# A change to a kernel

A Trainium2 kernel in raw Bass. Each change is traced through the code before it is run; then its result is given, and at the end why.

## The inputs

From the reference program:

~~~python
kernel_name = 'mk_sandwich_d1_jaxref_r8_deb0f5'
_drawn_inputs = setup_inputs
def setup_inputs(seed: int=0):
    np.random.seed(seed)
    _w = jnp.asarray
    def _L0_attn_setup():
        import jax, jax.numpy as jnp
        import numpy as np
        B, S, H = (4, 512, 128)
        GAMMA = 0.96875
        def decay_mask(seq_len, gamma, dtype=jnp.float32):
            i = jnp.arange(seq_len)[:, None]
            j = jnp.arange(seq_len)[None, :]
            exp = (i - j).astype(dtype)
            return jnp.where(i >= j, jnp.power(jnp.asarray(gamma, dtype), exp), jnp.zeros((), dtype))
        key = jax.random.key(seed)
        ks = jax.random.split(key, 6)
        sc = 1.0 / np.sqrt(H)
        return {'x': jax.random.normal(ks[0], (B, S, H), dtype=jnp.float32), 'Wq': jax.random.normal(ks[1], (H, H), dtype=jnp.float32) * sc, 'bq': jax.random.normal(ks[2], (H,), dtype=jnp.float32) * 0.01, 'Wk': jax.random.normal(ks[3], (H, H), dtype=jnp.float32) * sc, 'bk': jax.random.normal(ks[4], (H,), dtype=jnp.float32) * 0.01, 'Wv': jax.random.normal(ks[5], (H, H), dtype=jnp.float32) * sc}
    _L0_attn_in = _L0_attn_setup()
    def _L0_ffn_setup():
        import jax, jax.numpy as jnp
        import numpy as np
        D_IN, D_HID = (128, 512)
        def _ternary(key, shape):
            return jax.random.randint(key, shape, -1, 2).astype(jnp.float32)
        def _tlin(x, w, s):
            return jnp.einsum('bsi,oi->bso', x, w) * s
        key = jax.random.key(seed)
        ks = jax.random.split(key, 12)
        inv = lambda fan: 1.0 / np.sqrt(fan).astype(np.float32)
        return {'x': jax.random.normal(ks[0], (4, 256, D_IN), dtype=jnp.float32), 'w1_w': _ternary(ks[1], (D_HID, D_IN)), 'w1_s': jax.random.uniform(ks[2], (D_HID,), dtype=jnp.float32) * inv(D_IN), 'w2_w': _ternary(ks[3], (D_HID, D_IN)), 'w2_s': jax.random.uniform(ks[4], (D_HID,), dtype=jnp.float32) * inv(D_IN), 'h1_w': _ternary(ks[5], (D_HID, D_HID)), 'h1_s': jax.random.uniform(ks[6], (D_HID,), dtype=jnp.float32) * inv(D_HID), 'h2_w': _ternary(ks[7], (D_HID, D_HID)), 'h2_s': jax.random.uniform(ks[8], (D_HID,), dtype=jnp.float32) * inv(D_HID), 'w3_w': _ternary(ks[9], (D_IN, D_HID)), 'w3_s': jax.random.uniform(ks[10], (D_IN,), dtype=jnp.float32) * inv(D_HID)}
    _L0_ffn_in = _L0_ffn_setup()
    _d = {'L0_attn_x': _L0_attn_in['x'], 'L0_attn_Wq': _L0_attn_in['Wq'], 'L0_attn_bq': _L0_attn_in['bq'], 'L0_attn_Wk': _L0_attn_in['Wk'], 'L0_attn_bk': _L0_attn_in['bk'], 'L0_attn_Wv': _L0_attn_in['Wv'], 'L0_ffn_w1_w': _L0_ffn_in['w1_w'], 'L0_ffn_w1_s': _L0_ffn_in['w1_s'], 'L0_ffn_w2_w': _L0_ffn_in['w2_w'], 'L0_ffn_w2_s': _L0_ffn_in['w2_s'], 'L0_ffn_h1_w': _L0_ffn_in['h1_w'], 'L0_ffn_h1_s': _L0_ffn_in['h1_s'], 'L0_ffn_h2_w': _L0_ffn_in['h2_w'], 'L0_ffn_h2_s': _L0_ffn_in['h2_s'], 'L0_ffn_w3_w': _L0_ffn_in['w3_w'], 'L0_ffn_w3_s': _L0_ffn_in['w3_s']}
    _x0 = _d['L0_attn_x']
    _d['L0_attn_x'] = jax.random.normal(jax.random.fold_in(jax.random.key(seed), 1), (8, 1024, 128), dtype=_x0.dtype)
    del _x0
    return _d
def setup_inputs(seed=0):
    import zlib
    import numpy as np
    out = dict(_drawn_inputs(seed))
    spreads = {}
    factors = {'L0_attn_bq': 6.818, 'L0_attn_bk': 8.0}
    for name, (base, spread) in spreads.items():
        noise = np.random.default_rng([zlib.crc32(name.encode()), seed]).standard_normal(out[name].shape)
        drawn = base * np.exp(spread * noise) if base else spread * noise
        out[name] = jnp.asarray(drawn.astype(out[name].dtype))
    for name, factor in factors.items():
        out[name] = (out[name] * factor).astype(out[name].dtype)
    return out
~~~

## The kernel

This version passes the check below. Parts that the changes do not touch are left out, as marked.

~~~python
from contextlib import ExitStack
import numpy as np
import concourse.bass as bass
from concourse import mybir
F32 = mybir.dt.float32
F32R = mybir.dt.float32r
I32 = mybir.dt.int32
ALU = mybir.AluOpType
ACT = mybir.ActivationFunctionType
P = 128
EPS = 1e-5
GAMMA = 0.96875
CHUNKS = 4
TOK = CHUNKS * P
C_IDENT, C_TRI, C_GS, C_IGS2, C_EPS2 = 0, P, 2 * P, 2 * P + 1, 2 * P + 2
C_COLS = 2 * P + 3
A_Q, A_K, A_V, A_BQ, A_BK = 0, P, 2 * P, 3 * P, 3 * P + 1
A_COLS = 3 * P + 2
def decay_tables():
    j = np.arange(P, dtype=np.float64)
    gs = GAMMA ** ((P - 1 - j) / 2)
    table = np.zeros((P, C_COLS), np.float64)
    table[:, C_IDENT:C_IDENT + P] = np.eye(P)
    table[:, C_TRI:C_TRI + P] = (j[:, None] <= j[None, :]) * GAMMA ** -float(P)
    table[:, C_GS] = gs
    table[:, C_IGS2] = gs ** -2.0
    table[:, C_EPS2] = EPS * (gs / GAMMA ** (j + 1)) ** 2
    return table.astype(np.float32)
def sandwich(nc, x_dram, table_dram, attn_w_dram, ffn_w_dram, scales_dram, out_dram, hidden):
    K = hidden // P
    TILES = x_dram.shape[0] // TOK
# ... lines 32 to 36 left out
    W_COLS = W_3 + K * P
    S_1, S_2, S_H1, S_H2, S_3 = 0, K, 2 * K, 3 * K, 4 * K
    S_COLS = 4 * K + 1
    PIECES = [(W_1, W_H1), (W_H1, W_H2), (W_H2, W_3), (W_3, W_COLS)]
    x_tiles = x_dram.rearrange("(t c p) h -> t p c h", c=CHUNKS, p=P)
    out_tiles = out_dram.rearrange("(t c p) h -> t p c h", c=CHUNKS, p=P)
    with ExitStack() as ctx:
        def sb(name, shape, dt=F32):
            return ctx.enter_context(nc.sbuf_tensor(name, shape, dt))
        def sem(name):
            return ctx.enter_context(nc.semaphore(name))
        def bank(name):
            return ctx.enter_context(nc.psum_tensor(name, [P, TOK], F32))
        def split(name, shape):
            return sb(name + "_hi", shape, F32R), sb(name + "_lo", shape, F32R)
        table = sb("table", [P, C_COLS])
        attn_w = sb("attn_w", [P, A_COLS])
        scales = sb("scales", [P, S_COLS])
        w_raw = sb("w_raw", [P, W_COLS])
        w_hi, w_lo = split("w", [P, W_COLS])
# ... lines 57 to 62 left out
        ones = sb("ones", [P, 1])
        half_s1 = sb("half_s1", [P, K])
        silu_s = sb("silu_s", [P, K])
        neg_half = sb("neg_half", [P, CHUNKS])
        wq_aug = sb("wq_aug", [P, P])
        wk_aug = sb("wk_aug", [P, P])
        wv_aug = sb("wv_aug", [P, P])
        a_hi, a_lo = split("a", [P, P])
        v_hi, v_lo = split("v", [P, P])
        x_in = [sb(f"x_in{b}", [P, CHUNKS, P]) for b in range(2)]
        xs = sb("xs", [P, CHUNKS, P])
        xs_hi, xs_lo = split("xs", [P, CHUNKS, P])
        xsT_hi, xsT_lo = split("xsT", [P, TOK])
        y_hi, y_lo = split("y", [P, TOK])
        state = [sb(f"state{b}", [P, CHUNKS, P]) for b in range(2)]
        state_hi, state_lo = split("state", [P, CHUNKS, P])
        scores = sb("scores", [P, TOK])
        scores_hi, scores_lo = split("scores", [P, TOK])
        r_hi, r_lo = split("r", [P, TOK])
        attn_n = sb("attn_n", [P, CHUNKS, P])
        x1 = [sb(f"x1_{b}", [P, CHUNKS, P]) for b in range(2)]
        x1_late = sb("x1_late", [P, CHUNKS, P])
        x2 = sb("x2", [P, CHUNKS, P])
        x2T_hi, x2T_lo = split("x2T", [P, TOK])
        tanh_z = [sb(f"tanh_z{i}", [P, TOK]) for i in range(2)]
        gate = [sb(f"gate{i}", [P, TOK]) for i in range(2)]
        h_a = [sb(f"h_a{i}", [P, TOK]) for i in range(2)]
        h_g = [sb(f"h_g{m}", [P, TOK]) for m in range(K)]
        ha_hi, ha_lo = split("ha", [P, K, TOK])
        hb_hi, hb_lo = split("hb", [P, K, TOK])
        hc_hi, hc_lo = split("hc", [P, K, TOK])
        ffnT = sb("ffnT", [P, TOK])
        ffn_n = sb("ffn_n", [P, CHUNKS, P])
        result = [sb(f"result{b}", [P, CHUNKS, P]) for b in range(2)]
        stats = sb("stats", [P, 4, CHUNKS, 6])
        mean_var = sb("mean_var", [P, 4, CHUNKS, 2])
        var_eps = sb("var_eps", [P, 4, CHUNKS])
        rstd = sb("rstd", [P, 4, CHUNKS])
        neg_mr = sb("neg_mr", [P, 4, CHUNKS])
        ps_att = [bank(f"ps_att{i}") for i in range(2)]
        ps_h = [bank(f"ps_h{i}") for i in range(2)]
        ps_z = [[bank(f"ps_z{p}{i}") for i in range(2)] for p in range(2)]
        table_in, attn_in, scales_in = sem("table_in"), sem("attn_in"), sem("scales_in")
        w_in = [sem(f"w_in{i}") for i in range(len(PIECES))]
        x_loaded = [sem(f"x_loaded{b}") for b in range(2)]
        stored = [sem(f"stored{b}") for b in range(2)]
        consts_done, aug_done, gs_done = sem("consts_done"), sem("aug_done"), sem("gs_done")
        av_ps, av_done = sem("av_ps"), sem("av_done")
        half_s1_done, silu_s_done = sem("half_s1_done"), sem("silu_s_done")
        lo_sums_done, lo_sum_done, flag_ps, flag_done = sem("lo_sums_done"), sem("lo_sum_done"), sem("flag_ps"), sem("flag_done")
        w_hi_done = sem("w_hi_done")
        w_lo_done = [sem(f"w_lo_done{i}") for i in range(len(PIECES))]
        ln_stats = [sem(f"ln{i}_stats") for i in range(4)]
        ln_rstd = [sem(f"ln{i}_rstd") for i in range(4)]
        ln_bias = {i: sem(f"ln{i}_bias") for i in (1, 3)}
        xs_done, xs_hi_done, xs_lo_done = sem("xs_done"), sem("xs_hi_done"), sem("xs_lo_done")
        xsT_done, xsT_hi_done, xsT_lo_done = sem("xsT_done"), sem("xsT_hi_done"), sem("xsT_lo_done")
        y_ps, y_hi_done, y_lo_done = sem("y_ps"), sem("y_hi_done"), sem("y_lo_done")
        outer_ps, state_done = sem("outer_ps"), sem("state_done")
        state_hi_done, state_lo_done = sem("state_hi_done"), sem("state_lo_done")
        scores_ps, scores_done = sem("scores_ps"), sem("scores_done")
        scores_hi_done, scores_lo_done = sem("scores_hi_done"), sem("scores_lo_done")
        r_ps, r_hi_done, r_lo_done = sem("r_ps"), sem("r_hi_done"), sem("r_lo_done")
        attn_ps, attn_n_done, x1_done, x1_late_done = sem("attn_ps"), sem("attn_n_done"), sem("x1_done"), sem("x1_late_done")
        x2_done, x2T_ps, x2T_hi_done, x2T_lo_done = sem("x2_done"), sem("x2T_ps"), sem("x2T_hi_done"), sem("x2T_lo_done")
        z_ps, tanh_done, gate_done, silu_done = sem("z_ps"), sem("tanh_done"), sem("gate_done"), sem("silu_done")
        ha_hi_done, ha_lo_done = sem("ha_hi_done"), sem("ha_lo_done")
        h1_ps, gelu1_done, hb_hi_done, hb_lo_done = sem("h1_ps"), sem("gelu1_done"), sem("hb_hi_done"), sem("hb_lo_done")
        h2_ps, gelu2_done, hc_hi_done, hc_lo_done = sem("h2_ps"), sem("gelu2_done"), sem("hc_hi_done"), sem("hc_lo_done")
        hb_lo_last, hc_lo_last = sem("hb_lo_last"), sem("hc_lo_last")
        w3_ps, ffnT_done, ffn_ps, ffn_n_done, result_done = sem("w3_ps"), sem("ffnT_done"), sem("ffn_ps"), sem("ffn_n_done"), sem("result_done")
        last_n_done, last_result_done = sem("last_n_done"), sem("last_result_done")
        pool_turns, dve_turns = sem("pool_turns"), sem("dve_turns")
        def after(tile):
            q, b = tile
            return (q, 1) if b == 0 else (q + 1, 0)
        def before(tile):
            q, b = tile
            return (q - 1, 1) if b == 0 else (q, 0)
        def count(tile, per=1, upto=None):
            q, b = tile
            return q * (2 * per) + (b * per + (per if upto is None else upto))
        LAST = (TILES // 2 - 1, 1)
        STEADY_BANKS = dict(x=ps_att[0], y=ps_att[0], outer=ps_att[1], scores=ps_att[1], r=ps_att[0], attn=ps_att[1])
        FIRST_BANKS = [dict(x=ps_att[0], y=ps_h[1], outer=ps_z[0][0], scores=ps_z[1][0], r=ps_att[0], attn=ps_att[1]),
                       dict(x=ps_h[0], y=ps_h[1], outer=ps_z[0][1], scores=ps_z[1][1], r=ps_h[0], attn=ps_att[1])]
        def count_chain(tile, upto=None):
            q, b = tile
            return q * (2 * CHUNKS - 1) + (b * CHUNKS + (CHUNKS - b if upto is None else upto))
        def is_number(tile, number):
            return isinstance(tile[0], int) and tile[0] * 2 + tile[1] == number
        def first_sequence(tile):
            return isinstance(tile[0], int) and tile[0] == 0
        def att_bank(tile, stage):
            return (FIRST_BANKS[tile[1]] if first_sequence(tile) else STEADY_BANKS)[stage]
        def low_done(layer, tile, m):
            by_pool, by_dve = (hb_lo_done, hb_lo_last) if layer == 1 else (hc_lo_done, hc_lo_last)
            return (by_dve, count(tile)) if m == K - 1 else (by_pool, count(tile, K - 1, m + 1))
        def wait(eng, semaphore, value):
            if not isinstance(value, int) or value > 0:
                eng.wait_ge(semaphore, value)
        def by_itself(eng, turns):
            eng.sem_inc(turns, 1)
        def steps(run_body, fori):
            run_body((0, 0))
            run_body((0, 1))
            with fori(1, TILES // 2 - 1) as q:
                run_body((q, 0))
                run_body((q, 1))
            run_body((TILES // 2 - 1, 0), attend=False)
            run_body((TILES // 2 - 1, 1), attend=False, gated=False)
        def chunk(c):
            return slice(c * P, (c + 1) * P)
        def flat(t):
            return t[:].rearrange("p c h -> p (c h)")
        def low_parts(i):
            return (PIECES[i][1] - PIECES[i][0]) // TOK
        def split_low(eng, ops, i, parts=None):
            eng.wait_ge(w_hi_done, i + 1)
            for part in range(low_parts(i)) if parts is None else parts:
                at = PIECES[i][0] + part * TOK
                ops.tensor_tensor(w_lo[:, at:at + TOK], w_raw[:, at:at + TOK], w_hi[:, at:at + TOK].bitcast(F32), ALU.subtract).then_inc(w_lo_done[i], 1)
        block = ctx.enter_context(nc.Block())
        @block.sync
        def _(sp):
            def load(tile, q):
                wait(sp, x1_done, count((q - 1, tile)))
                sp.dma_start(x_in[tile][:], x_tiles[q * 2 + tile]).then_inc(x_loaded[tile], 16)
            def store(b, q):
                wait(sp, result_done, count((q, b)))
                sp.dma_start(out_tiles[q * 2 + b], result[b][:]).then_inc(stored[b], 16)
            load(0, 0)
            sp.dma_start(attn_w[:], attn_w_dram).then_inc(attn_in, 16)
            load(1, 0)
            for i, (lo, hi) in enumerate(PIECES):
                sp.dma_start(w_raw[:, lo:hi], ffn_w_dram[:, lo:hi]).then_inc(w_in[i], 16)
            load(0, 1)
# ... lines 200 to 213 left out
            sp.wait_ge(stored[1], 16 * (TILES // 2 + 1))
        @block.gpsimd
        def _(pool):
            def inverse_root(tile, i):
                wait(pool, ln_stats[i], count(tile, 3))
                nc.gpsimd.tensor_tensor(rstd[:, i, :], var_eps[:, i, :], neg_half[:], ALU.pow).then_inc(ln_rstd[i], 1)
            def round_hi(out, in_, done):
                by_itself(pool, pool_turns)
                nc.gpsimd.tensor_scalar(out, in_, 1.0, 1.0, ALU.mult, ALU.mult).then_inc(done, 1)
            def xs_rounded(tile):
                wait(pool, xs_done, count(tile))
                wait(pool, r_ps, count(before(tile)))
                round_hi(flat(xs_hi), flat(xs), xs_hi_done)
            def state_rounded(tile):
                wait(pool, state_done, count_chain(tile))
                wait(pool, r_ps, count(before(tile)))
                round_hi(flat(state_hi), flat(state[tile[1]]), state_hi_done)
            def scores_rounded(tile):
                wait(pool, scores_done, count(tile))
                wait(pool, r_ps, count(before(tile)))
                round_hi(scores_hi[:], scores[:], scores_hi_done)
            def silu_rounded(tile, m):
                wait(pool, silu_done, count(tile, K, m + 1))
                wait(pool, h1_ps, count(before(tile), K))
                round_hi(ha_hi[:, m, :], h_a[m % 2][:], ha_hi_done)
            def gelu_low(tile, m, layer):
                hi, lo, hi_done, lo_done = ((hb_hi, hb_lo, hb_hi_done, hb_lo_done) if layer == 1
                                            else (hc_hi, hc_lo, hc_hi_done, hc_lo_done))
                wait(pool, hi_done, count(tile, K, m + 1))
                nc.gpsimd.tensor_tensor(lo[:, m, :], h_g[m][:], hi[:, m, :].bitcast(F32), ALU.subtract).then_inc(lo_done, 1)
            def residual1(tile):
                b = tile[1]
                wait(pool, attn_n_done, count(tile))
                wait(pool, x1_late_done, count((tile[0] - 1, b)))
                nc.gpsimd.tensor_tensor(x1[b][:], attn_n[:], x_in[b][:], ALU.add).then_inc(x1_done, 1)
            def keep_x1(tile):
                wait(pool, result_done, count(before(tile)))
                by_itself(pool, pool_turns)
                nc.gpsimd.tensor_scalar(flat(x1_late), flat(x1[tile[1]]), 1.0, 1.0, ALU.mult, ALU.mult).then_inc(x1_late_done, 1)
            def residual2(tile):
                q, b = tile
                wait(pool, ffn_n_done, count(tile))
                wait(pool, x1_late_done, count(tile))
                if not isinstance(q, int) or q > 0:
                    wait(pool, stored[b], q * 16)
                nc.gpsimd.tensor_tensor(result[b][:], ffn_n[:], x1_late[:], ALU.add).then_inc(result_done, 1)
            def body(tile, attend=True, gated=True):
                ahead2, ahead1 = (tile[0] + 1, tile[1]), after(tile)
                finish = not is_number(tile, 0)
                if attend:
                    inverse_root(ahead2, 0)
                if gated:
                    inverse_root(ahead1, 1)
                gelu_low(tile, 0, 1)
                if attend:
                    xs_rounded(ahead2)
                if gated:
                    residual1(ahead1)
                gelu_low(tile, 1, 1)
                if not gated:
                    inverse_root(before(tile), 3)
                gelu_low(tile, 2, 1)
                if gated:
                    inverse_root(ahead1, 2)
                    if finish:
                        inverse_root(before(tile), 3)
                gelu_low(tile, 0, 2)
                if attend:
                    state_rounded(ahead2)
                if attend:
                    scores_rounded(ahead2)
                gelu_low(tile, 1, 2)
                if gated:
                    silu_rounded(ahead1, 0)
                    silu_rounded(ahead1, 1)
                if attend:
                    if finish:
                        residual2(before(tile))
                    keep_x1(tile)
                    gelu_low(tile, 2, 2)
                    silu_rounded(ahead1, 2)
                    silu_rounded(ahead1, 3)
                elif gated:
                    residual2(before(tile))
                    silu_rounded(ahead1, 2)
                    silu_rounded(ahead1, 3)
                    gelu_low(tile, 2, 2)
                    keep_x1(tile)
                else:
                    gelu_low(tile, 2, 2)
                    residual2(before(tile))
                    keep_x1(tile)
            pool.wait_ge(consts_done, 1)
            t0, t1 = (0, 0), (0, 1)
            inverse_root(t0, 0)
            xs_rounded(t0)
            state_rounded(t0)
            scores_rounded(t0)
            inverse_root(t1, 0)
            split_low(pool, nc.gpsimd, 0)
            split_low(pool, nc.gpsimd, 1, (0,))
            xs_rounded(t1)
            split_low(pool, nc.gpsimd, 1, (1, 2, 3))
            inverse_root(t0, 1)
            state_rounded(t1)
            residual1(t0)
            scores_rounded(t1)
            inverse_root(t0, 2)
            for m in range(K):
                silu_rounded(t0, m)
            steps(body, pool.Fori)
            inverse_root(LAST, 3)
        @block.scalar
        def _(act):
            def xsT_rounded(tile):
                wait(act, xsT_done, count(tile))
                wait(act, scores_ps, count(before(tile)))
                nc.scalar.activation(xsT_hi[:], att_bank(tile, "x")[:], ACT.Copy).then_inc(xsT_hi_done, 1)
            def y_rounded(tile):
                wait(act, y_ps, count(tile))
                wait(act, r_ps, count(before(tile)))
                nc.scalar.activation(y_hi[:], att_bank(tile, "y")[:], ACT.Copy).then_inc(y_hi_done, 1)
            def r_rounded(tile):
                wait(act, r_ps, count(tile))
                wait(act, attn_ps, count(before(tile)))
                nc.scalar.activation(r_hi[:], att_bank(tile, "r")[:], ACT.Copy).then_inc(r_hi_done, 1)
            def x2T_rounded(tile):
                wait(act, x2T_ps, count(tile))
                wait(act, z_ps, count(before(tile), K))
                nc.scalar.activation(x2T_hi[:], ps_att[0][:], ACT.Copy).then_inc(x2T_hi_done, 1)
            def normalise(i, source, out, done):
                for c in range(CHUNKS):
                    last = nc.scalar.activation(out[:, c, :], source[:, chunk(c)], ACT.Identity,
                                                bias=neg_mr[:, i, c:c + 1], scale=rstd[:, i, c:c + 1])
                last.then_inc(done, 1)
            def attn_normed(tile):
                wait(act, ln_bias[1], count(tile))
                wait(act, x1_done, count(before(tile)))
                normalise(1, att_bank(tile, "attn"), attn_n, attn_n_done)
            def ffn_scaled(tile):
                wait(act, w3_ps, count(tile))
                wait(act, ffn_ps, count(before(tile)))
                nc.scalar.activation(ffnT[:], ps_z[0][1][:], ACT.Identity, scale=scales[:, S_3:S_3 + 1]).then_inc(ffnT_done, 1)
            def ffn_normed(tile):
                wait(act, ln_bias[3], count(tile))
                wait(act, result_done, count(before(tile)))
                normalise(3, ps_z[0][0], ffn_n, ffn_n_done)
            def tanh_half(tile, m):
                wait(act, z_ps, count(tile, K, m + 1))
                wait(act, gate_done, count(tile, K, m - 1))
                nc.scalar.activation(tanh_z[m % 2][:], ps_z[m % 2][0][:], ACT.Tanh,
                                     scale=half_s1[:, m:m + 1]).then_inc(tanh_done, 1)
            def gelu(tile, m, layer):
                if layer == 1:
                    ps_ready, freed = h1_ps, (2, before(tile))
                    readers, out, s, done, hi_done = (h2_ps, count(before(tile), K)), hb_hi, S_H1, gelu1_done, hb_hi_done
                else:
                    ps_ready, freed = h2_ps, (1, tile)
                    readers, out, s, done, hi_done = (w3_ps, count(before(tile))), hc_hi, S_H2, gelu2_done, hc_hi_done
                s_m = scales[:, s + m:s + m + 1]
                wait(act, ps_ready, count(tile, K, m + 1))
                wait(act, *low_done(*freed, m))
                nc.scalar.activation(h_g[m][:], ps_h[m % 2][:], ACT.Gelu, scale=s_m).then_inc(done, 1)
                wait(act, *readers)
                nc.scalar.activation(out[:, m, :], ps_h[m % 2][:], ACT.Gelu, scale=s_m).then_inc(hi_done, 1)
            def body(tile, attend=True, gated=True):
                ahead2, ahead1 = (tile[0] + 1, tile[1]), after(tile)
                finish = not is_number(tile, 0)
                gelu(tile, 0, 1)
                if finish:
                    ffn_scaled(before(tile))
                if gated and not attend:
                    attn_normed(ahead1)
                gelu(tile, 1, 1)
                if gated and attend:
                    attn_normed(ahead1)
# ... lines 390 to 420 left out
            def w_rounded(i):
                lo, hi = PIECES[i]
                act.wait_ge(w_in[i], 16)
                nc.scalar.activation(w_hi[:, lo:hi], w_raw[:, lo:hi], ACT.Copy).then_inc(w_hi_done, 1)
            def low_summed(i):
                lo, hi = PIECES[i]
                act.wait_ge(w_lo_done[i], low_parts(i))
                if i > 0:
                    act.wait_ge(lo_sums_done, i)
                nc.scalar.activation(w_abs[:, 0:hi - lo], w_lo[:, lo:hi].bitcast(F32), ACT.Abs,
                                     accum_out=lo_sums[:, i:i + 1]).then_inc(lo_sums_done, 1)
            act.dma_start(table[:], table_dram).then_inc(table_in, 16)
            act.dma_start(scales[:], scales_dram).then_inc(scales_in, 16)
            act.wait_ge(consts_done, 2)
            nc.scalar.activation(warm[:], ones[:], ACT.Gelu)
            act.wait_ge(scales_in, 16)
            nc.scalar.mul(half_s1[:], scales[:, S_1:S_1 + K], 0.5).then_inc(half_s1_done, 1)
            t0, t1 = (0, 0), (0, 1)
            xsT_rounded(t0)
            y_rounded(t0)
# ... lines 441 to 443 left out
            r_rounded(t0)
            xsT_rounded(t1)
            w_rounded(3)
            y_rounded(t1)
            low_summed(0)
            attn_normed(t0)
# ... lines 450 to 452 left out
            low_summed(3)
            act.wait_ge(half_s1_done, 1)
            tanh_half(t0, 0)
            tanh_half(t0, 1)
            r_rounded(t1)
            tanh_half(t0, 2)
            tanh_half(t0, 3)
# ... lines 460 to 462 left out
        def _(dve):
            sub, mult, add = ALU.subtract, ALU.mult, ALU.add
            def token_stats(*norms):
                for tile, i, source in norms:
                    for c in range(CHUNKS):
                        last = nc.vector.bn_stats(stats[:, i, c, :], source(c))
                    last.then_inc(ln_stats[i], 1)
            def variances(*norms):
                for tile, i in norms:
                    dve.wait_ge(ln_stats[i], count(tile, 3, 1))
                    by_itself(dve, dve_turns)
                    for c in range(CHUNKS):
                        last = nc.vector.bn_aggr(mean_var[:, i, c, :], stats[:, i, c, :])
                    last.then_inc(ln_stats[i], 1)
                for tile, i in norms:
                    dve.wait_ge(ln_stats[i], count(tile, 3, 2))
                    eps = table[:, C_EPS2:C_EPS2 + 1] if i == 1 else eps_col[:]
                    factor = table[:, C_IGS2:C_IGS2 + 1] if i == 0 else ones[:]
                    nc.vector.tensor_scalar(var_eps[:, i, :], mean_var[:, i, :, 1], eps, factor, add, mult).then_inc(ln_stats[i], 1)
            def layer_stats(*norms):
                token_stats(*norms)
                variances(*[norm[:2] for norm in norms])
            def norm_bias(tile, i):
                wait(dve, ln_rstd[i], count(tile))
                nc.vector.scalar_tensor_tensor(neg_mr[:, i, :], mean_var[:, i, :, 0], -1.0, rstd[:, i, :], mult, mult).then_inc(ln_bias[i], 1)
            def lo_part(out, full, hi, done):
                nc.vector.tensor_tensor(out, full, hi.bitcast(F32), sub).then_inc(done, 1)
            def x_norm(tile):
                q, b = tile
                wait(dve, x_loaded[b], (q + 1) * 16)
                return tile, 0, lambda c: x_in[b][:, c, :]
            def x_stats(tile):
                layer_stats(x_norm(tile))
            def xs_normed(tile):
                b = tile[1]
                wait(dve, ln_rstd[0], count(tile))
                wait(dve, xs_hi_done, count(before(tile)))
                wait(dve, xs_lo_done, count(before(tile)))
                wait(dve, xsT_done, count(before(tile)))
                for c in range(CHUNKS):
                    last = nc.vector.tensor_scalar(xs[:, c, 0:P - 1], x_in[b][:, c, 0:P - 1], mean_var[:, 0, c, 0:1],
                                                   rstd[:, 0, c:c + 1], sub, mult)
                last.then_inc(xs_done, 1)
            def xs_low(tile):
                wait(dve, xs_hi_done, count(tile))
                lo_part(flat(xs_lo), flat(xs), flat(xs_hi), xs_lo_done)
            def xsT_low(tile):
                wait(dve, xsT_hi_done, count(tile))
                lo_part(xsT_lo[:], att_bank(tile, "x")[:], xsT_hi[:], xsT_lo_done)
            def state_chain(tile):
                b = tile[1]
                wait(dve, outer_ps, count(tile))
                wait(dve, state_hi_done, count(before(tile)))
                wait(dve, state_lo_done, count(before(tile)))
                for c in range(CHUNKS - b):
                    out = state[b][:, c + 1, :] if c < CHUNKS - 1 else state[1][:, 0, :]
                    wait(dve, state_done, count_chain(tile, c))
                    nc.vector.scalar_tensor_tensor(out, state[b][:, c, :], G128, att_bank(tile, "outer")[:, chunk(c)], mult, add).then_inc(state_done, 1)
            def state_low(tile):
                wait(dve, state_hi_done, count(tile))
                wait(dve, r_ps, count(before(tile)))
                lo_part(flat(state_lo), flat(state[tile[1]]), flat(state_hi), state_lo_done)
            def y_low(tile):
                wait(dve, y_hi_done, count(tile))
                lo_part(y_lo[:], att_bank(tile, "y")[:], y_hi[:], y_lo_done)
            def scores_masked(tile):
                wait(dve, scores_ps, count(tile))
                wait(dve, scores_hi_done, count(before(tile)))
                wait(dve, scores_lo_done, count(before(tile)))
                tri = table[:, None, C_TRI:C_TRI + P].to_broadcast([P, CHUNKS, P])
                nc.vector.tensor_tensor(scores[:].rearrange("p (c i) -> p c i", c=CHUNKS),
                                        att_bank(tile, "scores")[:].rearrange("p (c i) -> p c i", c=CHUNKS), tri, mult).then_inc(scores_done, 1)
            def scores_low(tile):
                wait(dve, scores_hi_done, count(tile))
                wait(dve, r_ps, count(before(tile)))
                lo_part(scores_lo[:], scores[:], scores_hi[:], scores_lo_done)
            def r_low(tile):
                wait(dve, r_hi_done, count(tile))
                lo_part(r_lo[:], att_bank(tile, "r")[:], r_hi[:], r_lo_done)
            def attn_norm(tile):
                wait(dve, attn_ps, count(tile))
                return tile, 1, lambda c: att_bank(tile, "attn")[:, chunk(c)]
            def attn_stats(tile):
                layer_stats(attn_norm(tile))
            def x1_norm(tile):
                wait(dve, x1_done, count(tile))
                return tile, 2, lambda c: x1[tile[1]][:, c, :]
            def x1_stats(tile):
                layer_stats(x1_norm(tile))
            def x2_normed(tile):
                wait(dve, ln_rstd[2], count(tile))
                wait(dve, x2T_ps, count(before(tile)))
                for c in range(CHUNKS):
                    last = nc.vector.tensor_scalar(x2[:, c, :], x1[tile[1]][:, c, :], mean_var[:, 2, c, 0:1],
                                                   rstd[:, 2, c:c + 1], sub, mult)
                last.then_inc(x2_done, 1)
            def x2T_low(tile):
                wait(dve, x2T_hi_done, count(tile))
                lo_part(x2T_lo[:], ps_att[0][:], x2T_hi[:], x2T_lo_done)
            def silu_gate(tile, m):
                wait(dve, tanh_done, count(tile, K, m + 1))
                wait(dve, silu_done, count(tile, K, m - 1))
                nc.vector.scalar_tensor_tensor(gate[m % 2][:], tanh_z[m % 2][:], 1.0, ps_z[m % 2][0][:], add, mult).then_inc(gate_done, 1)
            def silu_times(tile, m):
                wait(dve, gate_done, count(tile, K, m + 1))
                wait(dve, ha_hi_done, count(tile, K, m - 1))
                wait(dve, ha_lo_done, count(tile, K, m - 1))
                nc.vector.scalar_tensor_tensor(h_a[m % 2][:], gate[m % 2][:], silu_s[:, m:m + 1], ps_z[m % 2][1][:], mult, mult).then_inc(silu_done, 1)
            def ha_low(tile, m):
                wait(dve, ha_hi_done, count(tile, K, m + 1))
                lo_part(ha_lo[:, m, :], h_a[m % 2][:], ha_hi[:, m, :], ha_lo_done)
            def gelu_low(tile, m, layer):
                hi, lo, hi_done, lo_done = ((hb_hi, hb_lo, hb_hi_done, hb_lo_last) if layer == 1
                                            else (hc_hi, hc_lo, hc_hi_done, hc_lo_last))
                wait(dve, hi_done, count(tile, K, m + 1))
                lo_part(lo[:, m, :], h_g[m][:], hi[:, m, :], lo_done)
            def ffn_norm(tile):
                wait(dve, ffn_ps, count(tile))
                return tile, 3, lambda c: ps_z[0][0][:, chunk(c)]
            def ffn_stats(tile):
                layer_stats(ffn_norm(tile))
            def body(tile, attend=True, gated=True):
# ... lines 585 to 616 left out
                    state_chain(ahead2)
                if gated:
                    x2T_low(ahead1)
                if attend:
                    scores_masked(ahead2)
                    state_low(ahead2)
                    scores_low(ahead2)
                if gated and attend:
                    silu_gate(ahead1, 0)
                    silu_gate(ahead1, 1)
                    silu_times(ahead1, 0)
                    silu_times(ahead1, 1)
                    ha_low(ahead1, 0)
                    r_low(ahead2)
                    ha_low(ahead1, 1)
                    silu_gate(ahead1, 2)
                    silu_gate(ahead1, 3)
                    silu_times(ahead1, 2)
                    silu_times(ahead1, 3)
                    ha_low(ahead1, 2)
                    ha_low(ahead1, 3)
                elif gated:
                    for m in (0, 2):
                        silu_gate(ahead1, m)
                        silu_times(ahead1, m)
                        silu_gate(ahead1, m + 1)
                        silu_times(ahead1, m + 1)
                        ha_low(ahead1, m)
                        ha_low(ahead1, m + 1)
                gelu_low(tile, 3, 2)
            nc.vector.memset(neg_half[:], -0.5).then_inc(consts_done, 1)
            nc.vector.memset(ones[:], 1.0).then_inc(consts_done, 1)
            nc.vector.memset(eps_col[:], EPS).then_inc(consts_done, 1)
            nc.vector.memset(state[0][:, 0, :], 0.0).then_inc(consts_done, 1)
            t0, t1 = (0, 0), (0, 1)
            dve.wait_ge(table_in, 16)
            for c in range(CHUNKS):
                nc.vector.tensor_copy(xs[:, c, P - 1:P], table[:, C_GS:C_GS + 1]).then_inc(gs_done, 1)
            dve.wait_ge(consts_done, 4)
            x_stats(t0)
            dve.wait_ge(attn_in, 16)
            for w, col, bias in ((wq_aug, A_Q, A_BQ), (wk_aug, A_K, A_BK)):
                nc.vector.tensor_copy(w[:, P - 1:P], attn_w[:, bias:bias + 1]).then_inc(aug_done, 1)
                nc.vector.tensor_scalar(w[:, 0:P - 1], attn_w[:, col:col + P - 1], attn_w[:, col + P - 1:col + P],
                                        None, sub).then_inc(aug_done, 1)
            nc.vector.tensor_scalar(wv_aug[:], attn_w[:, A_V:A_V + P], attn_w[:, A_V + P - 1:A_V + P],
                                    None, sub).then_inc(aug_done, 1)
            dve.wait_ge(gs_done, CHUNKS)
            xs_normed(t0)
            dve.wait_ge(av_ps, 2)
            nc.vector.tensor_copy(a_hi[:], ps_z[1][0][:, 0:P]).then_inc(av_done, 1)
            nc.vector.tensor_copy(v_hi[:], ps_z[1][1][:, 0:P]).then_inc(av_done, 1)
            dve.wait_ge(av_done, 2)
            nc.vector.tensor_tensor(a_lo[:], ps_z[1][0][:, 0:P], a_hi[:].bitcast(F32), sub).then_inc(av_done, 1)
            nc.vector.tensor_tensor(v_lo[:], ps_z[1][1][:, 0:P], v_hi[:].bitcast(F32), sub).then_inc(av_done, 1)
            xsT_low(t0)
            xs_low(t0)
            token_stats(x_norm(t1))
            y_low(t0)
            state_chain(t0)
            variances((t1, 0))
            scores_masked(t0)
            state_low(t0)
            scores_low(t0)
            xs_normed(t1)
            split_low(dve, nc.vector, 2, (0, 1))
            r_low(t0)
            xs_low(t1)
            xsT_low(t1)
            dve.wait_ge(half_s1_done, 1)
            nc.vector.tensor_tensor(silu_s[:], half_s1[:], scales[:, S_2:S_2 + K], mult).then_inc(silu_s_done, 1)
            attn_stats(t0)
            y_low(t1)
            state_chain(t1)
            norm_bias(t0, 1)
            state_low(t1)
            scores_masked(t1)
            split_low(dve, nc.vector, 2, (2,))
            x1_stats(t0)
            scores_low(t1)
            split_low(dve, nc.vector, 2, (3,))
            x2_normed(t0)
            split_low(dve, nc.vector, 3)
            x2T_low(t0)
            dve.wait_ge(silu_s_done, 1)
            silu_gate(t0, 0)
            silu_times(t0, 0)
            silu_gate(t0, 1)
            silu_times(t0, 1)
            dve.wait_ge(lo_sums_done, len(PIECES))
            nc.vector.reduce_sum(lo_sum[:], lo_sums[:], axis=mybir.AxisListType.X).then_inc(lo_sum_done, 1)
            ha_low(t0, 0)
            ha_low(t0, 1)
            silu_gate(t0, 2)
            silu_times(t0, 2)
            r_low(t1)
            dve.wait_ge(flag_ps, 1)
            nc.vector.tensor_copy(flag[0:1, :], ps_h[1][0:1, 0:1]).then_inc(flag_done, 1)
            silu_gate(t0, 3)
            silu_times(t0, 3)
            ha_low(t0, 2)
            ha_low(t0, 3)
            steps(body, dve.Fori)
            ffn_stats(LAST)
            dve.wait_ge(ln_rstd[3], count(LAST))
            dve.wait_ge(result_done, TILES - 1)
            dve.wait_ge(x1_late_done, TILES)
            dve.wait_ge(stored[1], (TILES // 2 - 1) * 16)
            for h in range(2):
                for c in (2 * h, 2 * h + 1):
                    last = nc.vector.tensor_scalar(ffn_n[:, c, :], ps_z[0][0][:, chunk(c)], mean_var[:, 3, c, 0:1],
                                                   rstd[:, 3, c:c + 1], sub, mult)
                last.then_inc(last_n_done, 1)
            for h in range(2):
                part = slice(2 * h, 2 * h + 2)
                dve.wait_ge(last_n_done, h + 1)
                nc.vector.tensor_tensor(result[1][:, part, :], ffn_n[:, part, :], x1_late[:, part, :], add).then_inc(last_result_done, 1)
        @block.tensor
        def _(pe):
            def product(out, left, right, start, stop, exact=False):
                terms = [(0, 0), (0, 1)] if exact else [(0, 0), (0, 1), (1, 0)]
                for n, (i, j) in enumerate(terms):
                    last = nc.tensor.matmul(out, left[i], right[j], start=start and n == 0,
                                            stop=stop and n == len(terms) - 1)
                return last
            def cut(pair, *index):
                return [t[index] for t in pair]
            every = slice(None)
            def transpose4(out, source):
                for c in range(CHUNKS):
                    last = nc.tensor.transpose(out[:, chunk(c)], source(c), table[:, C_IDENT:C_IDENT + P])
                return last
            def xs_transposed(tile):
                wait(pe, xs_done, count(tile))
                if not first_sequence(tile):
                    wait(pe, r_lo_done, count(before(tile)))
                transpose4(att_bank(tile, "x"), lambda c: xs[:, c, :]).then_inc(xsT_done, 1)
            def outer_products(tile):
                wait(pe, xs_lo_done, count(tile))
                if not first_sequence(tile):
                    wait(pe, attn_n_done, count(before(tile)))
                for c in range(CHUNKS - tile[1]):
                    x_c = cut((xs_hi, xs_lo), every, c, every)
                    last = product(att_bank(tile, "outer")[:, chunk(c)], x_c, x_c, True, True)
                last.then_inc(outer_ps, 1)
            def queries(tile):
                wait(pe, xsT_lo_done, count(tile))
                product(att_bank(tile, "y")[:], [a_hi[:], a_lo[:]], [xsT_hi[:], xsT_lo[:]], True, True).then_inc(y_ps, 1)
            def score_blocks(tile):
                wait(pe, y_lo_done, count(tile))
                if not first_sequence(tile):
                    wait(pe, state_done, count_chain(tile))
                for c in range(CHUNKS):
                    last = product(att_bank(tile, "scores")[:, chunk(c)], cut((xsT_hi, xsT_lo), every, chunk(c)),
                                   cut((y_hi, y_lo), every, chunk(c)), True, True)
                last.then_inc(scores_ps, 1)
            def retained(tile, chunks=range(CHUNKS)):
                wait(pe, scores_lo_done, count(tile))
                wait(pe, state_lo_done, count(tile))
                for c in chunks:
                    out = att_bank(tile, "r")[:, chunk(c)]
                    first = tile[1] == 0 and c == 0
# ... lines 779 to 785 left out
            def values(tile):
                wait(pe, r_lo_done, count(tile))
                if first_sequence(tile):
                    wait(pe, attn_n_done, count(before(tile)))
                for c in range(CHUNKS):
                    last = product(att_bank(tile, "attn")[:, chunk(c)], cut((r_hi, r_lo), every, chunk(c)), [v_hi[:], v_lo[:]], True, True)
                last.then_inc(attn_ps, 1)
            def x2_transposed(tile, behind=True):
                wait(pe, x2_done, count(tile))
                wait(pe, *((y_lo_done, count(after(tile))) if behind else (r_lo_done, count(tile))))
                transpose4(ps_att[0], lambda c: x2[:, c, :]).then_inc(x2T_ps, 1)
            def keep_warm(bank, products):
                for _ in range(products):
                    nc.tensor.matmul(bank[:, 0:P], table[:, C_IDENT:C_IDENT + P], table[:, C_TRI:C_TRI + P], start=True, stop=True)
            def weight(column, m, k=0):
                at = column + k * hidden + m * P
                return [w_hi[:, at:at + P], w_lo[:, at:at + P]]
            def gated_layer(tile, m, exact=False):
                if m == 0:
                    wait(pe, x2T_lo_done, count(tile))
                    wait(pe, ffn_n_done, count((tile[0] - 1, tile[1])))
                wait(pe, silu_done, count(tile, K, m - 1))
                for i, column in enumerate((W_1, W_2)):
                    last = product(ps_z[m % 2][i][:], weight(column, m), [x2T_hi[:], x2T_lo[:]], True, True, exact)
                last.then_inc(z_ps, 1)
            def ffn_parts(exact):
                def hidden_layer(tile, m, layer, ks=range(K)):
                    if layer == 1:
                        parts, column, done = (ha_hi, ha_lo), W_H1, h1_ps
                        freed = (hb_hi_done, tile) if m >= 2 else (hc_hi_done, before(tile))
                    else:
# ... lines 817 to 822 left out
                    for k in ks:
                        if m == 0:
                            wait(pe, *((ha_lo_done, count(tile, K, k + 1)) if layer == 1 else low_done(1, tile, k)))
                        last = product(ps_h[m % 2][:], weight(column, m, k), cut(parts, every, k, every), k == 0, k == K - 1, exact)
                    if ks[-1] == K - 1:
                        last.then_inc(done, 1)
                def last_layer(tile):
                    wait(pe, silu_done, count(after(tile), K, 3) if tile is not LAST else TILES * K)
                    for k in range(K):
                        wait(pe, *low_done(2, tile, k))
                        at = W_3 + k * P
                        last = product(ps_z[0][1][:], [w_hi[:, at:at + P], w_lo[:, at:at + P]],
                                       cut((hc_hi, hc_lo), every, k, every), k == 0, k == K - 1, exact)
                    last.then_inc(w3_ps, 1)
                def ffn_transposed(tile):
                    wait(pe, ffnT_done, count(tile))
                    transpose4(ps_z[0][0], lambda c: ffnT[:, chunk(c)]).then_inc(ffn_ps, 1)
# ... lines 840 to 895 left out
            nc.tensor.transpose(ps_z[1][1][:, 0:P], wv_aug[:], table[:, C_IDENT:C_IDENT + P]).then_inc(av_ps, 1)
            t0, t1 = (0, 0), (0, 1)
            keep_warm(ps_h[0], 2)
            xs_transposed(t0)
# ... lines 900 to 905 left out
            retained(t0)
            xs_transposed(t1)
            keep_warm(ps_h[1], 5)
            values(t0)
            queries(t1)
            outer_products(t1)
            score_blocks(t1)
            keep_warm(ps_z[0][0], 23)
            retained(t1, (0, 1))
            keep_warm(ps_z[0][0], 1)
            x2_transposed(t0, behind=False)
            retained(t1, (2,))
            gated_layer(t0, 0)
            gated_layer(t0, 1)
            retained(t1, (3,))
            gated_layer(t0, 2)
            pe.wait_ge(lo_sum_done, 1)
            nc.tensor.matmul(ps_h[1][0:1, 0:1], lo_sum[:], ones[:], start=True, stop=True).then_inc(flag_ps, 1)
            gated_layer(t0, 3)
            keep_warm(ps_att[0], 8)
            values(t1)
            pe.wait_ge(flag_done, 1)
            any_lo = pe.value_load(flag[0:1, 0:1].bitcast(I32))
# ... lines 929 to 932 left out
def kernel(**inputs):
# ... lines 934 to 939 left out
    def by_input(w):
        return w.T.reshape(-1, P, w.shape[0]).transpose(1, 0, 2).reshape(P, -1)
    def by_partition(s):
        return s.reshape(-1, P).T
    arrays = {
# ... lines 945 to 947 left out
        "ffn_w": np.concatenate([by_input(a[f"ffn_{n}_w"]) for n in ("w1", "w2", "h1", "h2", "w3")], axis=1),
        "scales": np.concatenate([by_partition(a[f"ffn_{n}_s"]) for n in ("w1", "w2", "h1", "h2", "w3")], axis=1),
    }
    arrays = {f"in_{n}": np.ascontiguousarray(v) for n, v in arrays.items()}
    nc = _bacc.Bacc("TRN2", target_bir_lowering=False, num_devices=1)
    args = [nc.dram_tensor(n, v.shape, F32, kind="ExternalInput").ap() for n, v in arrays.items()]
    out = nc.dram_tensor("out_0", (batch * seq, d), F32, kind="ExternalOutput").ap()
# ... lines 955 to 958 left out
~~~

## The check

Each version is built for the chip and then run in the instruction-level simulator with its race detector on. The run must end, and the outputs must be finite and agree with the reference within bounds. A version can fail by a data race, a semaphore race, a deadlock, NaN or inf, wrong values, a read of memory that it has not written, or a refusal by the build. The simulator fills memory that was never written with NaN and refuses most reads of bytes that still belong to an earlier tile. The race detector takes semaphore waits and drains, with what follows from them, as order. Queue order serves between TensorE's matmuls and transposes, except in the row-tile case below; on another engine it does not order a compute instruction's write after an earlier compute instruction's read, whatever the distance. It also counts as data races, when nothing orders them, two engines on one PSUM bank and 32-partition quadrant, reads included; two matmuls from different row tiles of one tiling mode into one bank and quadrant; and two Pool instructions in which different Q7 cores both read or both write the same 16 partitions, the cores being counted from each operand's start partition. A wait on an engine's compute instruction covers its earlier compute instructions. Most reads of SBUF or PSUM bytes last written under another tensor's name are refused, padding included.

## Change 1, to the kernel above

~~~diff
--- before.py
+++ after.py
@@ -131,6 +131,7 @@
         h2_ps, gelu2_done, hc_hi_done, hc_lo_done = sem("h2_ps"), sem("gelu2_done"), sem("hc_hi_done"), sem("hc_lo_done")
         hb_lo_last, hc_lo_last = sem("hb_lo_last"), sem("hc_lo_last")
         w3_ps, ffnT_done, ffn_ps, ffn_n_done, result_done = sem("w3_ps"), sem("ffnT_done"), sem("ffn_ps"), sem("ffn_n_done"), sem("result_done")
+        ha_lo_first = sem("ha_lo_first")
         last_n_done, last_result_done = sem("last_n_done"), sem("last_result_done")
         pool_turns, dve_turns = sem("pool_turns"), sem("dve_turns")
         def after(tile):
@@ -313,14 +314,19 @@
             split_low(pool, nc.gpsimd, 0)
             split_low(pool, nc.gpsimd, 1, (0,))
             xs_rounded(t1)
-            split_low(pool, nc.gpsimd, 1, (1, 2, 3))
+            split_low(pool, nc.gpsimd, 1, (1, 2))
             inverse_root(t0, 1)
             state_rounded(t1)
             residual1(t0)
             scores_rounded(t1)
+            split_low(pool, nc.gpsimd, 1, (3,))
             inverse_root(t0, 2)
-            for m in range(K):
+            for m in range(2):
                 silu_rounded(t0, m)
+                pool.wait_ge(ha_hi_done, m + 1)
+                nc.gpsimd.tensor_tensor(ha_lo[:, m, :], h_a[m][:], ha_hi[:, m, :].bitcast(F32), ALU.subtract).then_inc(ha_lo_first, 1)
+            silu_rounded(t0, 2)
+            silu_rounded(t0, 3)
             steps(body, pool.Fori)
             inverse_root(LAST, 3)
         @block.scalar
@@ -679,18 +685,18 @@
             state_low(t0)
             scores_low(t0)
             xs_normed(t1)
+            dve.wait_ge(half_s1_done, 1)
+            nc.vector.tensor_tensor(silu_s[:], half_s1[:], scales[:, S_2:S_2 + K], mult).then_inc(silu_s_done, 1)
             split_low(dve, nc.vector, 2, (0, 1))
             r_low(t0)
             xs_low(t1)
             xsT_low(t1)
-            dve.wait_ge(half_s1_done, 1)
-            nc.vector.tensor_tensor(silu_s[:], half_s1[:], scales[:, S_2:S_2 + K], mult).then_inc(silu_s_done, 1)
             attn_stats(t0)
             y_low(t1)
             state_chain(t1)
             norm_bias(t0, 1)
+            scores_masked(t1)
             state_low(t1)
-            scores_masked(t1)
             split_low(dve, nc.vector, 2, (2,))
             x1_stats(t0)
             scores_low(t1)
@@ -705,11 +711,11 @@
             silu_times(t0, 1)
             dve.wait_ge(lo_sums_done, len(PIECES))
             nc.vector.reduce_sum(lo_sum[:], lo_sums[:], axis=mybir.AxisListType.X).then_inc(lo_sum_done, 1)
-            ha_low(t0, 0)
-            ha_low(t0, 1)
             silu_gate(t0, 2)
             silu_times(t0, 2)
             r_low(t1)
+            dve.wait_ge(ha_lo_first, 2)
+            dve.sem_inc(ha_lo_done, 2)
             dve.wait_ge(flag_ps, 1)
             nc.vector.tensor_copy(flag[0:1, :], ps_h[1][0:1, 0:1]).then_inc(flag_done, 1)
             silu_gate(t0, 3)
~~~

### Trace

1. The hunks, in order.
   - Hunk 1 adds a semaphore `ha_lo_first`.
   - Hunk 2 (Pool prologue) moves part 3 of piece 1 of `w_lo` behind `scores_rounded(t1)`. For m = 0, 1 it adds a Pool subtraction into `ha_lo[:, m, :]` that increments `ha_lo_first`.
   - Hunk 3 (Vector prologue) moves the write of `silu_s` ahead of `split_low(dve, nc.vector, 2, (0, 1))` and swaps `scores_masked(t1)` with `state_low(t1)`.
   - Hunk 4 (Vector prologue) removes `ha_low(t0, 0)` and `ha_low(t0, 1)`. After `r_low(t1)` it adds `dve.wait_ge(ha_lo_first, 2)` and `dve.sem_inc(ha_lo_done, 2)`.

2. Is the new semaphore sound in its counts? Pool increments `ha_lo_first` once for m = 0 and once for m = 1, and the only printed wait asks for 2, which needs both. No intermediate value is waited on. That closes by count.

3. Does the moved piece 1 part still arrive? `low_summed(1)` needs `w_lo_done[1]` at `low_parts(1)`. Piece 1 is one hidden-by-hidden matrix: K = 4, 4 * 512 = 2048 columns, 4 parts. Pool still makes parts 0, then 1 and 2, then 3, so the total stays 4. Part 3 now stands behind `residual1(t0)` and `scores_rounded(t1)`.
   - `residual1(t0)` needs `attn_n_done` 1, from ACT's `attn_normed(t0)`, printed directly after `low_summed(0)`. `low_summed(0)` needs only piece 0, made earlier on Pool.
   - `scores_rounded(t1)` needs `scores_done` 2, which follows from `y_rounded(t1)`, placed earlier on ACT, and `y_low(t1)`.
   Nothing in that chain uses `low_summed(1)`, provided it is in ACT lines 450 to 452, which are left out. No cycle is visible here.

4. Are the added Pool subtractions legal and ordered? Operands `h_a[m]`, `ha_hi[:, m, :]` and `ha_lo[:, m, :]` are all SBUF, starting at partition 0, so no PSUM operand reaches Pool. `silu_rounded(t0, m)` waits for `silu_done` m + 1, covering the Vector write of `h_a[m]`. `pool.wait_ge(ha_hi_done, m + 1)` covers Pool's own write of `ha_hi`. The high part is written by `round_hi` before the subtraction reads it, under the same name. This closes.

5. Does moving `silu_s` break its inputs? `dve.wait_ge(half_s1_done, 1)` moves with it. ACT issues `nc.scalar.mul(half_s1[:], ...)` before `xsT_rounded(t0)`, after `act.wait_ge(scales_in, 16)`. The result is read only after `dve.wait_ge(silu_s_done, 1)`. Sound.

6. Does the swap of `scores_masked(t1)` and `state_low(t1)` create a circle? `scores_masked(t1)` waits for `scores_ps` 2, `scores_hi_done` 1 and `scores_lo_done` 1. The latter two come from t0, earlier. `scores_ps` 2 needs `y_lo_done` 2, from `y_low(t1)` ahead of it on Vector, and the first-sequence branch of `score_blocks` omits the state wait. `state_low(t1)` waits for `state_hi_done` 2 and `r_ps` 1; Pool's `state_rounded(t1)` precedes `scores_rounded(t1)`. PE's `retained(t1)` waits for both low parts whichever comes first. No circle.

7. Which increments left with the removed calls? `ha_low(t0, 0)` and `ha_low(t0, 1)` each ended in `.then_inc(ha_lo_done, 1)` through `lo_part`, both before `silu_times(t0, 2)`. The replacement adds 2 to `ha_lo_done`, so the final total per tile is still 4: 2 from `sem_inc`, then one each for m = 2 and 3. The total agrees, but is the position early enough for every waiter?

8. The waiters on `ha_lo_done` include `silu_times`: `wait(dve, ha_lo_done, count(tile, K, m - 1))`. For tile (0, 0), `count` gives 0 * 8 + (0 * 4 + upto) = m - 1.
   - m = 0: value -1, and `wait` emits nothing for an integer not above 0.
   - m = 1: value 0, nothing emitted.
   - m = 2: value 1, a real wait for `ha_lo_done` >= 1.
   - m = 3: value 2, a real wait.
   For a middle trip in the body, tile (1, 0), m = 2 gives 8 + 1 = 9; there the `ha_low` calls for m = 0 and 1 still precede it.

9. The Vector stream after the change reads, in order: `silu_gate(t0, 0)`, `silu_times(t0, 0)`, `silu_gate(t0, 1)`, `silu_times(t0, 1)`, the wait on `lo_sums_done` and `reduce_sum`, `silu_gate(t0, 2)`, `silu_times(t0, 2)`, `r_low(t1)`, `dve.wait_ge(ha_lo_first, 2)`, `dve.sem_inc(ha_lo_done, 2)`. At `silu_times(t0, 2)` the value of `ha_lo_done` is 0. Can something else raise it? Pool's new subtractions raise `ha_lo_first`, not `ha_lo_done`. Every printed increment of `ha_lo_done` is either in `ha_low`, on Vector, or the new `sem_inc`, also on Vector. The first of them is behind the blocked wait in the same stream, and the Trainium skill's architecture page gives each engine its own instruction stream and program counter, so a later `sem_inc` cannot pass an unsatisfied wait ahead of it.

10. Could a left-out line supply the increment? The diff alters none of those lines. An additional producer in the prologue would also have shifted the exact counts of 1 to 4 that `hidden_layer` uses for `ha_lo_done`, so nothing printed supports one.

11. The stall spreads: `silu_done` stops at 2, so Pool's `silu_rounded(t0, 2)` waits for 3, and PE's `gated_layer(t0, 3)` waits for `silu_done` 2 and passes, but `values(t1)` needs `r_lo_done` 2 from `r_low(t1)`, behind the block. No engine can release Vector.

12. Weighing: the data dependences of the new Pool work and the reordered calls trace as sound. The self-wait at `silu_times(t0, 2)` is met on every schedule, before the loop and before any output. The forecast is a deadlock on Vector, waiting for `ha_lo_done` >= 1 while its own `sem_inc` stands later in its stream.

Verdict before the run: it deadlocks (chance of passing: 2 in 100).

### Result

The version deadlocked.

~~~text
DeadlockException: Deadlock detected!
simulate(): machine quiescent with 11 timeline(s) still parked — deadlock:
  Core 0: DVE waits for an instruction of its own.
  The program has branches, so an instruction said to be still to come may never run.
  Core 0: DVE is stuck at I-1291 (TensorScalarPtr, kernel.py:576): ha_lo_done (Sem170) is 0 and must be >= 1. DVE I-1295 (EventSemaphore, just before kernel.py:720) would add 2, but comes 2 instructions after this wait, on the same engine; 22 more instructions would add to it.
  Core 0: SP is stuck at I-62 (DMACopy, kernel.py:191): x1_done (Sem159) is 1 and must be >= 2. PL I-197 (TensorTensor, kernel.py:249) would add 1, but comes 9 instructions after I-181, where PL is stuck; 4 more instructions would add to it.
  Core 0: PL is stuck at I-181 (EventSemaphore, just before kernel.py:223): silu_done (Sem168) is 2 and must be >= 3. DVE I-1291 (TensorScalarPtr, kernel.py:576) would add 1, but DVE is stuck at it; 21 more instructions would add to it.
  Core 0: ACT is stuck at I-61
~~~

## Trying a fix

Steps 8 and 9 found this: DVE I-1291 is `silu_times(t0, 2)`, needing `ha_lo_done` >= 1 at value 0, while I-1295, the added `sem_inc` of 2, stands behind it. The handover must precede that call. The printed message is cut at ACT's entry.

~~~diff
--- before.py
+++ after.py
@@ -713,8 +713,8 @@
             nc.vector.reduce_sum(lo_sum[:], lo_sums[:], axis=mybir.AxisListType.X).then_inc(lo_sum_done, 1)
             silu_gate(t0, 2)
+            dve.wait_ge(ha_lo_first, 2)
+            dve.sem_inc(ha_lo_done, 2)
             silu_times(t0, 2)
             r_low(t1)
-            dve.wait_ge(ha_lo_first, 2)
-            dve.sem_inc(ha_lo_done, 2)
             dve.wait_ge(flag_ps, 1)
             nc.vector.tensor_copy(flag[0:1, :], ps_h[1][0:1, 0:1]).then_inc(flag_done, 1)
~~~

Pool's first two subtractions need only `silu_done` 2, supplied by the earlier `silu_times(t0, 1)`, so Vector's wait can end. Vector then raises `ha_lo_done` to 2 before its waits for 1 and 2; the total stays 4. The wait also protects Pool's reads of `h_a` from the next writes. The main risk is a second fault in the moved prologue work, especially around left-out ACT lines, but the printed dependences show no circle. Chance of passing: 90 in 100.

The patched version passed the check.

The run confirms that the early handover frees `silu_times(t0, 2)`; no chip ran it. The patch cures the fault and keeps every hunk. It orders more than the data needs: `silu_times(t0, 2)` and `r_low(t1)` now stand behind Pool's m = 1 subtraction too, though writing `h_a[0]` needs m = 0 alone. "need only `silu_done` 2" is false: `pool.wait_ge(ha_hi_done, m + 1)` and Pool's earlier `inverse_root(t0, 2)` wait too.

## Why change 1 failed

The deciding rule is in the code: `silu_times` does `wait(dve, ha_lo_done, count(tile, K, m - 1))`. Before the change, `ha_low(t0, 0)` and `ha_low(t0, 1)` stood ahead of `silu_times(t0, 2)` on Vector and met it.

A chip would hang too (not run). The architecture page of the Trainium skill gives each engine one instruction stream with its own program counter, and no other engine raises `ha_lo_done` in the printed code.

The trace in hindsight. The forecast was right, by the real cause. Steps 8 and 9 decided it, and they hold: the first worked out the wait value, the second placed the increment behind the wait in the same stream.

Step 3 rested partly on left-out ACT lines for the place of `low_summed(1)`. Step 10 argued from printed counts that no left-out line supplies an increment, and the value 0 in the message settles that. The patched version keeps the moved piece 1 part, the early `silu_s` and the swapped `scores_masked(t1)`, and the check found no fault in them as they stand together; no run tested one of them alone.

To carry over. When work moves to another engine and its old completion count is passed on by a `sem_inc`, evaluate each wait on that count in the forwarding engine's own stream, and check that the increment stands before the first wait that the other increments do not already meet, and before any wait there whose own producer needs it. A correct final total does not show this.
